# A change to a kernel

A Trainium2 kernel in raw Bass. Each change is traced through the code before it is run; then its result is given, and at the end why.

## The inputs

From the reference program:

~~~python
kernel_name = 'mk_gnn_preln_d1_gnn_r64_e48b2e'
_drawn_inputs = setup_inputs
def setup_inputs(seed: int=0):
    np.random.seed(seed)
    _w = jnp.asarray
    def _rec_inputs():
        import jax
        import jax.numpy as jnp
        _gk = jax.random.key(seed)
        x = -0.0005121 + 1.001 * jax.random.normal(jax.random.fold_in(_gk, 1), (100000, 64), jnp.float32)
        src = jax.random.randint(jax.random.fold_in(_gk, 2), (25000,), 0, 100000, jnp.int32)
        dst = jax.random.randint(jax.random.fold_in(_gk, 3), (25000,), 0, 100000, jnp.int32)
        _o = jnp.argsort(dst, stable=True)
        src = src[_o]
        dst = dst[_o]
        edge_attr_64 = -6.74381e-05 + 0.999835 * jax.random.normal(jax.random.fold_in(_gk, 11), (25000, 64), jnp.float32)
        return (x, src, dst, edge_attr_64)
    x, src, dst, edge_attr_64 = _rec_inputs()
    def _L0_gnn_setup():
        import jax, jax.numpy as jnp
        import numpy as np
        N_NODES = 50000
        N_EDGES = 1250000
        D_NODE = 64
        D_EDGE = 64
        M_OUT = 64
        U_OUT = 64
        key = jax.random.key(seed)
        k1, k2, k3, k4, k5, k6 = jax.random.split(key, 6)
        H = jax.random.normal(k1, (N_NODES, D_NODE), dtype=jnp.float32)
        Xe = jax.random.normal(k2, (N_EDGES, D_EDGE), dtype=jnp.float32)
        id_Xe = jax.random.randint(k3, (2, N_EDGES), 0, N_NODES, dtype=jnp.int64)
        M_W = jax.random.normal(k4, (M_OUT, D_NODE + D_EDGE), dtype=jnp.float32) * 0.05
        M_b = jnp.zeros((M_OUT,), dtype=jnp.float32)
        U_W = jax.random.normal(k5, (U_OUT, D_NODE + M_OUT), dtype=jnp.float32) * 0.05
        U_b = jnp.zeros((U_OUT,), dtype=jnp.float32)
        return {'H': H, 'Xe': Xe, 'id_Xe': id_Xe, 'M_W': M_W, 'M_b': M_b, 'U_W': U_W, 'U_b': U_b}
    _L0_gnn_all = _L0_gnn_setup()
    _L0_gnn_in = {k: v for k, v in _L0_gnn_all.items() if k in ('M_W', 'M_b', 'U_W', 'U_b')}
    del _L0_gnn_all
    return {'x': x, 'src': src, 'dst': dst, 'edge_attr_64': edge_attr_64, 'L0_gnn_M_W': _L0_gnn_in['M_W'], 'L0_gnn_M_b': _L0_gnn_in['M_b'], 'L0_gnn_U_W': _L0_gnn_in['U_W'], 'L0_gnn_U_b': _L0_gnn_in['U_b']}
def setup_inputs(seed=0):
    import zlib
    import numpy as np
    out = dict(_drawn_inputs(seed))
    spreads = {'L0_gnn_M_b': (0.0, 0.741), 'L0_gnn_U_b': (0.0, 0.1)}
    factors = {}
    for name, (base, spread) in spreads.items():
        noise = np.random.default_rng([zlib.crc32(name.encode()), seed]).standard_normal(out[name].shape)
        drawn = base * np.exp(spread * noise) if base else spread * noise
        out[name] = jnp.asarray(drawn.astype(out[name].dtype))
    for name, factor in factors.items():
        out[name] = (out[name] * factor).astype(out[name].dtype)
    return out
~~~

## The kernel

This version passes the check below. Parts that the changes do not touch are left out, as marked.

~~~python
import concourse.bass as bass
from concourse import mybir
from concourse.alu_op_type import AluOpType as ALU
from contextlib import ExitStack
F32 = mybir.dt.float32
I32 = mybir.dt.int32
ACT = mybir.ActivationFunctionType
AX = mybir.AxisListType
P = 128
D = 64
EPS = 1e-5
def gnn_kernel(nc, x, src, dst, edge_attr, M_W, M_b, U_W, U_b, out):
    N = x.shape[0]
    E = src.shape[0]
    G = 8
    GROUP = 2 * P
    CHUNK = G * GROUP
    CHUNKS = N // CHUNK
    HEAD = N - CHUNKS * CHUNK
    HEAD_G = HEAD // GROUP
    HEAD_P = (HEAD - HEAD_G * GROUP) // 2
    R = 2 * G
    HALF = R // 2 * D
    NX = 4
    PAIRS = CHUNKS // 2
    assert CHUNKS % NX == 0 and HEAD % 2 == 0
    J = 8
    BLOCK = P * J
    BLOCKS = -(-E // BLOCK)
    REST_P = (E - (BLOCKS - 1) * BLOCK) // J
    LAG = 3
    assert REST_P * J == E - (BLOCKS - 1) * BLOCK and BLOCKS % 2 == 1 and LAG % 2 == 1
    assert PAIRS - 1 + 2 == BLOCKS and (BLOCKS - LAG - 2) % 2 == 0
    HALF_AT, NODE_AT, YW = 2 * D, 2 * D + 1, 2 * D + 4
    WINDOW = 112
    TILES = -(-E // P)
    FAR = 1 << 20
    FINE = 200
    COARSE = E // FINE
    Q = (CHUNKS + 1) * G // 4
    assert COARSE * FINE == E and COARSE <= P and Q <= P
    ctx = ExitStack()
    with ctx:
        def sb(name, shape, dt=F32):
            return ctx.enter_context(nc.sbuf_tensor(name, shape, dt))
        given = []
        def sem(name, n=0):
            s = ctx.enter_context(nc.semaphore(name))
            if n:
                given.append((s, n))
            return s
        def over(s, n):
            return n + sum(g for t, g in given if t is s)
        messages = nc.dram_tensor("messages", [BLOCKS * BLOCK, YW], F32, kind="Internal").ap()
        table = nc.dram_tensor("table", [(CHUNKS + 1) * CHUNK, D], F32, kind="Internal").ap()
        first_dram = nc.dram_tensor("first_dram", [4 * Q], I32, kind="Internal").ap()
# ... lines 57 to 65 left out
        MH, ME, UH, UZ = range(4)
# ... lines 67 to 88 left out
        unfit_sum = sb("unfit_sum", [P, 1])
        general = sb("general", [1, 1], I32)
        xs = [sb(f"xs{k}", [P, R, D]) for k in range(NX)]
        win = [sb(f"win{k}", [P, G, YW]) for k in range(NX)]
        xc = [sb(f"xc{k}", [P, R, D]) for k in range(2)]
        sq = sb("sq", [P, R, D])
        total = sb("total", [P, R])
        var = sb("var", [P, R])
        dev = sb("dev", [P, R])
        rdev = sb("rdev", [P, R])
        base = sb("base", [P, 1])
        hit = [sb(f"hit{k}", [P, G, P]) for k in range(2)]
        hT = [sb(f"hT{k}", [P, 2, HALF]) for k in range(2)]
        res = [sb(f"res{k}", [P, R, D]) for k in range(2)]
        src_all = sb("src_all", [P, BLOCKS, J], I32)
        dst_all = sb("dst_all", [P, BLOCKS, J], I32)
        half_i = sb("half_i", [P, BLOCKS, J], I32)
        odd_i = sb("odd_i", [P, BLOCKS, J], I32)
        number_all = sb("number_all", [P, BLOCKS, J, 2])
# ... lines 108 to 133 left out
        bank = [ctx.enter_context(nc.psum_tensor(f"bank{k}", [P, 512], F32)) for k in range(8)]
        turned = bank[0:2]
        pre = [bank[2:4], bank[4:6]]
# ... lines 137 to 200 left out
        t_written = sem("t_written")
        x_loaded = [sem(f"x_loaded{k}") for k in range(NX)]
        win_loaded = [sem(f"win_loaded{k}") for k in range(NX)]
        n_total = sem("n_total")
        n_centred = sem("n_centred")
        n_squared = sem("n_squared")
        n_var = sem("n_var", 1)
        n_dev = sem("n_dev")
        n_rdev = sem("n_rdev")
        n_h = sem("n_h")
        n_base = sem("n_base")
        hit_ready = sem("hit_ready")
        n_turned = sem("n_turned", 4)
        hT_ready = sem("hT_ready", 2)
        pre_ready = sem("pre_ready", 8)
        res_ready = sem("res_ready", 4)
        stored = [sem(f"stored{k}", 16) for k in range(2)]
        def node_rows(t, begin):
            return t[bass.ds(begin, CHUNK), :].rearrange("(g p i) d -> p g (i d)", g=G, i=2)
        def by_group(tile):
            return tile[:].rearrange("p (g i) d -> p g (i d)", i=2)
        def spread(stat, n):
            return stat[:].unsqueeze(2).to_broadcast([P, n, D])
        def pair_of(tile, q):
            return tile[:, 2 * q:2 * q + 2, :].rearrange("p i d -> p (i d)")
        def edges(i, m):
            return 2 * i + m, m % 2, i + m // 2
        def chunk(i, m):
            return NX * i + m, m
        def turns(i, m):
            return i + m // NX
        def chunk_begin(i, m):
            return 0 if isinstance(i, int) and NX * i + m == CHUNKS else HEAD + (NX * i + m) * CHUNK
        def wait_alone(engine, s, value):
            engine.wait_ge(s, value)
            engine.sem_inc(went, 1)
        def both_ways(engine, fast, slow):
            engine.wait_ge(general_ready, 1)
            unfits = engine.value_load(general[0:1, 0:1], min_val=0, max_val=1)
            with engine.If(unfits == 0):
                fast()
            with engine.Else():
                slow()
        def blocks_alone(engine, step):
            with engine.Fori(0, (BLOCKS - LAG) // 2) as i:
                for k in range(2):
                    step(*edges(i, LAG + k))
        def pairs(engine, pair, windows):
            def block_of(i, m):
                there = windows and not (isinstance(i, int) and LAG + 2 * i + m // 2 >= BLOCKS)
                return edges(i, LAG + m // 2) if there else None
            pair(0, 0, block_of(0, 0), None, windows)
            loops = (BLOCKS - LAG - 1) // 2
            with engine.Fori(0, loops) as i:
                for m in (2, 4):
                    pair(i, m, block_of(i, m), block_of(i, m - 2), windows)
            for j in range(2 * loops + 1, PAIRS):
                pair(0, 2 * j, block_of(0, 2 * j), block_of(0, 2 * j - 2), windows)
            pair(0, CHUNKS, None, None, windows)
        block = ctx.enter_context(nc.Block())
        @block.sync
        def _(sp):
            for s, n in given:
                sp.sem_inc(s, n)
            def by_edge(dram, b, n, m=P):
                return dram[b * BLOCK:b * BLOCK + n * m * J].rearrange("(b p j) -> p b j", p=m, j=J)
            def load_edges(b, k, t, n=P):
                if t is not None:
                    wait_alone(sp, e_turned, b - 1)
                sp.dma_start(ea[k][:n, :, :], edge_attr[bass.ds(b * BLOCK, n * J), :].rearrange("(p j) d -> p j d", j=J)).then_inc(ea_loaded[k], 16)
# ... lines 271 to 277 left out
            for dram, tile in ((src, src_all), (dst, dst_all)):
                sp.dma_start(tile[:REST_P, BLOCKS - 1:BLOCKS, :], by_edge(dram, BLOCKS - 1, 1, REST_P)).then_inc(index_loaded[1], 16)
            sp.wait_ge(weight_cleared, 1)
            for w, (m, at) in enumerate([(M_W, 0), (M_W, D), (U_W, 0), (U_W, D)]):
# ... lines 282 to 303 left out
            def load_windows(i, m):
                n, _ = chunk(i, m)
                if isinstance(i, int) and n == CHUNKS:
                    slots = (BLOCKS // 2 + 1, BLOCKS // 2)
                else:
                    slots = i + (m // 2 + 1) // 2 + 1, i + (m // 2 + 2) // 2
                for k in range(2):
                    wait_alone(sp, ys_stored[k], over(ys_stored[k], 16 * slots[k]))
                wait_alone(sp, pre_ready, over(pre_ready, 2 * (n - 3)))
                _, starts = nc.values_load_multi_w_load_instructions(first_row[0:1, bass.ds(n * G, G)], engines=[sp.engine], min_val=0, max_val=E)
                for g in range(G):
                    sp.dma_start(win[m % NX][:WINDOW, g, :], messages[bass.ds(starts[g], WINDOW), :]).then_inc(win_loaded[m % NX], 16)
            def fast():
                def edges_and_windows(i, m, next_block, last):
                    if next_block:
                        b, k, t = next_block
                        load_edges(b, k, t, REST_P if last else P)
                    load_windows(i, m)
                    load_windows(i, m + 1)
                sp.wait_ge(bias_rows, 16 * 2 * NX)
                loops = (BLOCKS - 1 - LAG - 2) // 2 - 1
                edges_and_windows(0, 0, None, False)
# ... lines 326 to 331 left out
                load_windows(0, CHUNKS)
            def slow():
                with sp.Fori(0, (BLOCKS - LAG - 3) // 2 ) as i:
                    for k in range(2):
                        load_edges(*edges(i, LAG + 2 + k))
                for b in range(LAG + 2 + 2 * ((BLOCKS - LAG - 3) // 2), BLOCKS):
                    load_edges(*edges(0, b), REST_P if b == BLOCKS - 1 else P)
                sp.wait_ge(bias_ready, 1)
                for c in range(CHUNKS + 1):
                    sp.dma_start(table[c * CHUNK:(c + 1) * CHUNK, :].rearrange("(p r) d -> p (r d)", p=P), node_bias[:]).then_inc(table_filled, 16)
                sp.wait_ge(ys_stored[0], over(ys_stored[0], 16 * (BLOCKS // 2 + 1)))
                sp.wait_ge(ys_stored[1], over(ys_stored[1], 16 * (BLOCKS // 2)))
                sp.wait_ge(table_filled, 16 * (CHUNKS + 1))
                sp.dma_start(yt[:], messages[0:P, :]).then_inc(y_loaded, 16)
                with sp.Fori(1, TILES) as t:
                    wait_alone(sp, t_written, 16 * t)
                    sp.dma_start(yt[:], messages[bass.ds(t * P, P), :]).then_inc(y_loaded, 16)
                sp.wait_ge(t_written, 16 * TILES)
                sp.wait_ge(bias_rows, 16 * 2 * NX)
                def load_table(i, m):
                    n, _ = chunk(i, m)
                    wait_alone(sp, pre_ready, over(pre_ready, 2 * (n - 3)))
                    sp.dma_start(win[m % NX][:, :, 0:2 * D], node_rows(table, chunk_begin(i, m))).then_inc(win_loaded[m % NX], 16)
                with sp.Fori(0, CHUNKS // NX) as i:
                    for m in range(NX):
                        load_table(i, m)
                load_table(0, CHUNKS)
            both_ways(sp, fast, slow)
        @block.gpsimd
        def _(pool):
            nc.gpsimd.memset(src_all[:], 0).then_inc(index_cleared, 1)
            nc.gpsimd.memset(dst_all[:], FAR).then_inc(index_cleared, 1)
            nc.gpsimd.memset(weight_in[:], 0.0).then_inc(weight_cleared, 1)
            nc.gpsimd.iota(column[:], pattern=[[1, P]], base=0, channel_multiplier=0, allow_small_or_imprecise_dtypes=True).then_inc(const_ready, 1)
            nc.gpsimd.iota(row[:], pattern=[[0, 1]], base=0, channel_multiplier=1, allow_small_or_imprecise_dtypes=True).then_inc(const_ready, 1)
            nc.gpsimd.iota(begin_i[:], pattern=[[GROUP, 5]], base=HEAD, channel_multiplier=4 * GROUP).then_inc(plan_const, 1)
            nc.gpsimd.iota(allowed_i[:], pattern=[[0, 2]], base=0, channel_multiplier=1).then_inc(plan_const, 1)
            def gather(b, k, t, used=True):
                if used:
                    wait_alone(pool, gathered[k], 16 * J * t)
                nc.gpsimd.tensor_copy(src_i[k][:], src_all[:, b, :] if isinstance(b, int) else src_all[:, bass.ds(b, 1), :].rearrange("p b j -> p (b j)")).then_inc(src_ready, 1)
                if used:
                    wait_alone(pool, g_centred, b - 1)
                wait_alone(pool, src_ready, b + 1)
                for j in range(J):
                    pool.indirect_dma_start(out=xg[k][:, j, :], out_offset=None, in_=x[:, :],
                                            in_offset=bass.IndirectOffsetOnAxis(ap=src_i[k][:, j:j + 1], axis=0)).then_inc(gathered[k], 16)
            pool.wait_ge(index_loaded[0], 32)
            gather(*edges(0, 0), False)
            nc.gpsimd.iota(slot[:], pattern=[[P, G], [1, P]], base=0, channel_multiplier=0, allow_small_or_imprecise_dtypes=True).then_inc(const_ready, 1)
            gather(*edges(0, 1), False)
            pool.wait_ge(coarse_ready, 1)
            for s in range(5):
                pool.indirect_dma_start(out=fine[:Q, s, :], out_offset=None, in_=dst.rearrange("(r c) -> r c", c=FINE),
                                        in_offset=bass.IndirectOffsetOnAxis(ap=coarse_i[:Q, s:s + 1], axis=0)).then_inc(fine_loaded, 16)
            gather(*edges(0, 2))
            pool.wait_ge(index_loaded[1], 64)
            with pool.Fori(0, (BLOCKS - LAG) // 2) as i:
                for k in range(2):
                    gather(*edges(i, LAG + k))
            def slow():
                nc.gpsimd.memset(t_old[:], 0.0).then_inc(t_cleared, 1)
                pool.wait_ge(t_cleared, 1)
                with pool.Fori(0, TILES) as t:
                    wait_alone(pool, y_read, t + 1)
                    pool.indirect_dma_start(out=t_old[:], out_offset=None, in_=table[:, :],
                                            in_offset=bass.IndirectOffsetOnAxis(ap=read_i[:], axis=0),
                                            bounds_check=N - 1, oob_is_err=False).then_inc(t_read, 16)
                    wait_alone(pool, t_summed, t + 1)
                    wait_alone(pool, y_write, t + 1)
                    pool.indirect_dma_start(out=table[:, :], out_offset=bass.IndirectOffsetOnAxis(ap=write_i[:], axis=0),
                                            in_=t_new[:], in_offset=None,
                                            bounds_check=N - 1, oob_is_err=False).then_inc(t_written, 16)
            both_ways(pool, lambda: None, slow)
        @block.vector
        def _(dve):
            dve.wait_ge(const_ready, 2)
            nc.vector.tensor_scalar(ident[:], column[:], row[:], None, ALU.is_equal).then_inc(ident_ready, 1)
            nc.vector.memset(eps_t[:], EPS).then_inc(ident_ready, 1)
            nc.vector.memset(ones[:], 1.0).then_inc(ident_ready, 1)
            nc.vector.tensor_scalar(below[:], column[:], row[:], None, ALU.is_lt).then_inc(ident_ready, 1)
            for k in range(2):
                nc.vector.memset(hit[k][:], 1.0).then_inc(ident_ready, 1)
# ... lines 415 to 419 left out
            def step(instruction):
                steps.append(instruction.then_inc(plan_step, 1))
                dve.wait_ge(plan_step, len(steps))
            def number_blocks(b, n):
                part = slice(b, b + n)
                step(nc.vector.tensor_single_scalar(half_i[:, part, :], dst_all[:, part, :], 1, ALU.logical_shift_right))
                step(nc.vector.tensor_single_scalar(odd_i[:, part, :], dst_all[:, part, :], 1, ALU.bitwise_and))
                step(nc.vector.tensor_copy(number_all[:, part, :, 0:1], half_i[:, part, :].unsqueeze(3)))
                step(nc.vector.tensor_copy(number_all[:, part, :, 1:2], dst_all[:, part, :].unsqueeze(3)))
                step(nc.vector.tensor_scalar(side_all[:, part, :, 0:1], odd_i[:, part, :].unsqueeze(3), -1.0, 1.0, ALU.mult, ALU.add))
                step(nc.vector.tensor_copy(side_all[:, part, :, 1:2], odd_i[:, part, :].unsqueeze(3)))
            def edge_centre(b, k, t):
                dve.wait_ge(gathered[k], 16 * J * (t + 1))
                nc.vector.tensor_reduce(total_g[:], xg[k][:], AX.X, ALU.add).then_inc(g_total, 1)
                dve.wait_ge(ys_stored[k], over(ys_stored[k], 16 * t))
                nc.vector.tensor_copy(ys[k][:, :, HALF_AT:NODE_AT + 1], number_all[:, bass.ds(b, 1), :, :].rearrange("p b j c -> p (b j) c")).then_inc(g_number, 1)
                nc.vector.tensor_copy(side[k][:], side_all[:, bass.ds(b, 1), :, :].rearrange("p b j c -> p (b j) c")).then_inc(g_side, 1)
                dve.wait_ge(g_total, b + 1)
                dve.wait_ge(h_turned, over(h_turned, b))
                nc.vector.scalar_tensor_tensor(out=hg[:], in0=spread(total_g, J), scalar=-1.0 / D, in1=xg[k][:],
                                               op0=ALU.mult, op1=ALU.add).then_inc(g_centred, 1)
            def edge_variance(b, k, t):
                dve.wait_ge(g_squared, b + 1)
                nc.vector.tensor_reduce(var_g[:], sqg[:], AX.X, ALU.add).then_inc(g_var, 1)
            def edge_scale(b, k, t):
                dve.wait_ge(g_dev, b + 1)
                nc.vector.reciprocal(rdev_g[:], dev_g[:]).then_inc(g_rdev, 1)
                dve.wait_ge(g_rdev, b + 1)
                nc.vector.tensor_tensor(hg[:], hg[:], spread(rdev_g, J), ALU.mult).then_inc(g_h, 1)
            def edge_norm(b, k, t):
                edge_centre(b, k, t)
                edge_variance(b, k, t)
                edge_scale(b, k, t)
# ... lines 453 to 470 left out
            def plan_end():
# ... lines 472 to 482 left out
                step(nc.vector.tensor_scalar(unfit[:Q, 2:6], wide[:Q], float(WINDOW), None, ALU.is_gt))
                nc.vector.tensor_reduce(unfit_sum[:], unfit[:, 0:6], AX.X, ALU.max).then_inc(unfit_ready, 1)
                dve.wait_ge(unfit_counted, 1)
                nc.vector.tensor_scalar(general[:], pb[0:1, 0:1], 1.0, None, ALU.min).then_inc(general_ready, 1)
            dve.wait_ge(index_loaded[0], 32)
            number_blocks(0, LAG)
# ... lines 489 to 501 left out
            def centre(i, m):
                n, _ = chunk(i, m)
                dve.wait_ge(x_loaded[m % NX], 16 * (turns(i, m) + 1))
                nc.vector.tensor_reduce(total[:], xs[m % NX][:], AX.X, ALU.add).then_inc(n_total, 1)
                dve.wait_ge(n_total, n + 1)
                dve.wait_ge(n_turned, over(n_turned, 2 * n - 2))
                nc.vector.scalar_tensor_tensor(out=xc[m % 2][:], in0=spread(total, R), scalar=-1.0 / D, in1=xs[m % NX][:],
                                               op0=ALU.mult, op1=ALU.add).then_inc(n_centred, 1)
            def find_hits(i, m):
                n, _ = chunk(i, m)
                odd = isinstance(i, int) and n == CHUNKS
                dve.wait_ge(win_loaded[m % NX], 16 * G * (turns(i, m) + 1))
                dve.wait_ge(pre_ready, over(pre_ready, 2 * n - 2))
                dve.wait_ge(n_base, n + 1)
                nc.vector.scalar_tensor_tensor(out=hit[m % 2][:WINDOW], in0=slot[:WINDOW], scalar=0.0 if odd else base[:WINDOW, 0:1],
                                               in1=win[m % NX][:WINDOW, :, HALF_AT:HALF_AT + 1].to_broadcast([WINDOW, G, P]),
                                               op0=ALU.add, op1=ALU.is_equal).then_inc(hit_ready, 1)
                if not odd:
                    dve.wait_ge(hit_ready, n + 1)
                    nc.vector.tensor_scalar(base[:], base[:], float(CHUNK // 2), None, ALU.add).then_inc(n_base, 1)
            def variance(i, m):
                n, _ = chunk(i, m)
                dve.wait_ge(n_squared, n + 1)
                nc.vector.tensor_reduce(var[:], sq[:], AX.X, ALU.add).then_inc(n_var, 1)
            def scale(i, m):
                n, _ = chunk(i, m)
                dve.wait_ge(n_dev, n + 1)
                nc.vector.reciprocal(rdev[:], dev[:]).then_inc(n_rdev, 1)
                dve.wait_ge(n_rdev, n + 1)
                nc.vector.tensor_tensor(xc[m % 2][:], xc[m % 2][:], spread(rdev, R), ALU.mult).then_inc(n_h, 1)
            def finish(i, m):
                n, _ = chunk(i, m)
                dve.wait_ge(stored[m % 2], over(stored[m % 2], 16 * (2 * i + m // 2)))
                for h in range(2):
                    dve.wait_ge(pre_ready, over(pre_ready, 2 * n + h + 1))
                    half = slice(h * G, (h + 1) * G)
                    nc.vector.scalar_tensor_tensor(out=res[m % 2][:, half, :], in0=pre[m % 2][h][:].rearrange("p (r d) -> p r d", d=D),
                                                   scalar=0.0, in1=xs[m % NX][:, half, :], op0=ALU.max, op1=ALU.add).then_inc(res_ready, 1)
            def pair(i, m, b, prev, windows):
                begins = isinstance(i, int) and m == 0
                centre(i, m)
                if b:
                    edge_centre(*b)
                if windows:
                    find_hits(i, m)
                variance(i, m)
                if b:
                    edge_variance(*b)
                if not begins:
                    finish(i, m - 2)
                scale(i, m)
                if b:
                    edge_scale(*b)
                if isinstance(i, int) and m == CHUNKS:
                    finish(i, m - 1)
                    finish(i, m)
                    return
                centre(i, m + 1)
                if windows:
                    find_hits(i, m + 1)
                variance(i, m + 1)
                if not begins:
                    finish(i, m - 1)
                scale(i, m + 1)
            def slow():
                blocks_alone(dve, edge_norm)
                with dve.Fori(0, TILES) as t:
                    dve.wait_ge(y_loaded, 16 * t + 16)
                    nc.vector.tensor_copy(dcol[:], yt[:, NODE_AT:NODE_AT + 1].to_broadcast([P, P])).then_inc(y_cols, 1)
                    nc.vector.tensor_copy(read_i[:], yt[:, NODE_AT:NODE_AT + 1]).then_inc(y_read, 1)
                    dve.wait_ge(y_rows, t + 1)
                    nc.vector.tensor_scalar(same[:], pa[:, 0:P], yt[:, NODE_AT:NODE_AT + 1], None, ALU.is_equal).then_inc(y_same, 1)
                    dve.wait_ge(y_same, t + 1)
                    nc.vector.tensor_tensor(earlier[:], same[:], below[:], ALU.mult).then_inc(y_earlier, 1)
                    dve.wait_ge(y_earlier, t + 1)
                    nc.vector.tensor_reduce(n_before[:], earlier[:], AX.X, ALU.add).then_inc(y_before, 1)
                    dve.wait_ge(y_before, t + 1)
                    nc.vector.tensor_scalar(at_f[:], n_before[:], 0.0, float(FAR), ALU.is_gt, ALU.mult).then_inc(y_at, 1)
                    dve.wait_ge(y_at, t + 1)
                    nc.vector.tensor_tensor(write_i[:], at_f[:], yt[:, NODE_AT:NODE_AT + 1], ALU.add).then_inc(y_write, 1)
                    dve.wait_ge(y_sum, t + 1)
                    dve.wait_ge(t_read, 16 * t + 16)
                    nc.vector.tensor_tensor(t_half[:], pb[:, 0:D], t_old[:], ALU.add).then_inc(t_halfway, 1)
                    dve.wait_ge(t_halfway, t + 1)
                    nc.vector.tensor_tensor(t_new[:], pb[:, D:2 * D], t_half[:], ALU.add).then_inc(t_summed, 1)
                pairs(dve, pair, False)
            both_ways(dve, lambda: pairs(dve, pair, True), slow)
        @block.scalar
        def _(act):
            act.wait_ge(ident_ready, 9)
            act.wait_ge(bias_loaded, 48)
            def edge_square(b, k, t):
                act.wait_ge(g_centred, b + 1)
                nc.scalar.activation(sqg[:], hg[:], ACT.Square, scale=D ** -0.5).then_inc(g_squared, 1)
            def edge_features(b, k, t):
                act.wait_ge(e_turned, b + 1)
                nc.scalar.copy(eaT[:], pa[:, :]).then_inc(eaT_ready, 1)
            def edge_deviation(b, k, t):
                act.wait_ge(g_var, b + 1)
                nc.scalar.activation(dev_g[:], var_g[:], ACT.Sqrt, bias=eps_t[:]).then_inc(g_dev, 1)
            def edge_relu(b, k, t):
                act.wait_ge(h_turned, over(h_turned, b + 1))
                nc.scalar.activation(hgT[:], pa[:, :], ACT.Relu).then_inc(hgT_ready, 1)
            def edge_message(b, k, t):
                act.wait_ge(g_msg, b + 1)
                nc.scalar.activation(msgT[:], pa[:, :], ACT.Relu, bias=msg_bias[:]).then_inc(msgT_ready, 1)
            def edge_rows(b, k, t, s):
                if s == 0:
                    act.wait_ge(g_update, b + 1)
                    act.wait_ge(g_side, b + 1)
                    act.wait_ge(ys_stored[k], over(ys_stored[k], 16 * t))
                for j in range(J):
                    done = nc.scalar.activation(ys[k][:, j, s * D:(s + 1) * D], pb[:, j * D:(j + 1) * D], ACT.Identity, scale=side[k][:, j, s:s + 1])
                done.then_inc(ys_ready, 1)
            def edge_store(b, k, t):
                act.wait_ge(ys_ready, over(ys_ready, 2 * b + 2))
                act.wait_ge(g_number, b + 1)
                act.dma_start(messages[bass.ds(b * BLOCK, BLOCK), :].rearrange("(p j) d -> p j d", j=J), ys[k][:]).then_inc(ys_stored[k], 16)
            def edge_copies(b, k, t):
                for part in (edge_features, edge_square, edge_deviation, edge_relu, edge_message):
                    part(b, k, t)
                for s in range(2):
                    edge_rows(b, k, t, s)
                edge_store(b, k, t)
            for b in range(LAG):
                edge_copies(*edges(0, b))
            def square(i, m):
                n, _ = chunk(i, m)
                act.wait_ge(n_centred, n + 1)
                act.wait_ge(n_var, over(n_var, n))
                nc.scalar.activation(sq[:], xc[m % 2][:], ACT.Square, scale=D ** -0.5).then_inc(n_squared, 1)
            def deviation(i, m):
                n, _ = chunk(i, m)
                act.wait_ge(n_var, over(n_var, n + 1))
                nc.scalar.activation(dev[:], var[:], ACT.Sqrt, bias=eps_t[:]).then_inc(n_dev, 1)
            def relu(i, m):
                n, _ = chunk(i, m)
                act.wait_ge(pre_ready, over(pre_ready, 2 * (n - 1)))
                for h in range(2):
                    act.wait_ge(n_turned, over(n_turned, 2 * n + h + 1))
                    nc.scalar.activation(hT[m % 2][:, h, :], turned[h][:], ACT.Relu).then_inc(hT_ready, 1)
            def store(i, m):
                n, _ = chunk(i, m)
                act.wait_ge(res_ready, over(res_ready, 2 * n + 2))
                act.dma_start(node_rows(out, chunk_begin(i, m)), by_group(res[m % 2])).then_inc(stored[m % 2], 16)
                if not (isinstance(i, int) and n + NX > CHUNKS):
                    act.dma_start(by_group(xs[m % NX]), node_rows(x, chunk_begin(i, m + NX))).then_inc(x_loaded[m % NX], 16)
            def pair(i, m, b, prev, windows):
                begins = isinstance(i, int) and m == 0
                if not begins:
                    relu(i, m - 1)
                if b:
                    edge_features(*b)
                square(i, m)
                if b:
                    edge_square(*b)
                if prev:
                    edge_rows(*prev, 0)
                deviation(i, m)
                if b:
                    edge_deviation(*b)
                if prev:
                    edge_rows(*prev, 1)
                    edge_store(*prev)
                if not begins:
                    store(i, m - 2)
                relu(i, m)
                if isinstance(i, int) and m == CHUNKS:
                    store(i, m - 1)
                    act.wait_ge(res_ready, over(res_ready, 2 * CHUNKS + 2))
                    act.dma_start(out[0:HEAD_G * GROUP, :].rearrange("(g p i) d -> p g (i d)", g=HEAD_G, i=2),
                                  by_group(res[0])[:, 0:HEAD_G, :]).then_inc(stored[0], 16)
                    act.dma_start(out[HEAD_G * GROUP:HEAD, :].rearrange("(p i) d -> p (i d)", i=2),
                                  by_group(res[0])[:HEAD_P, HEAD_G, :]).then_inc(stored[0], 16)
                    act.wait_ge(stored[0], over(stored[0], 16 * (CHUNKS // 2 + 2)))
                    act.wait_ge(stored[1], over(stored[1], 16 * (CHUNKS // 2)))
                    return
                if b:
                    edge_relu(*b)
                square(i, m + 1)
                if b:
                    edge_message(*b)
                deviation(i, m + 1)
                if not begins:
                    store(i, m - 1)
            def slow():
                blocks_alone(act, edge_copies)
                pairs(act, pair, False)
            both_ways(act, lambda: pairs(act, pair, True), slow)
        @block.tensor
        def _(pe):
            pe.wait_ge(ident_ready, 9)
            pe.wait_ge(weight_loaded, 16 * 8)
            for w in range(4):
                last = nc.tensor.transpose(pa[:, w * P:(w + 1) * P], weight_in[:, w, :], ident[:])
            last.then_inc(weight_turned, 1)
            pe.wait_ge(plan_cols, 1)
            nc.tensor.transpose(pb[:, 0:COARSE], dcol[:COARSE, :], ident[:COARSE, :COARSE]).then_inc(plan_turned, 1)
            pe.wait_ge(weight_ready, 1)
            pe.wait_ge(coarse_ready, 1)
            def edge_turn_features(b, k, t):
                pe.wait_ge(ea_loaded[k], 16 * (t + 1))
                pe.wait_ge(msgT_ready, over(msgT_ready, b))
                for q in range(J // 2):
                    done = nc.tensor.transpose(pa[:, q * P:(q + 1) * P], pair_of(ea[k], q), ident[:])
                done.then_inc(e_turned, 1)
            def edge_turn_rows(b, k, t):
                pe.wait_ge(g_h, b + 1)
                pe.wait_ge(eaT_ready, b + 1)
                for q in range(J // 2):
                    done = nc.tensor.transpose(pa[:, q * P:(q + 1) * P], pair_of(hg, q), ident[:])
                done.then_inc(h_turned, 1)
            def edge_message(b, k, t):
                pe.wait_ge(hgT_ready, b + 1)
                nc.tensor.matmul(pa[:, :], weight[:, MH, :], hgT[:], start=True, stop=False)
                nc.tensor.matmul(pa[:, :], weight[:, ME, :], eaT[:], start=False, stop=True).then_inc(g_msg, 1)
            def edge_update(b, k, t):
                pe.wait_ge(msgT_ready, over(msgT_ready, b + 1))
                pe.wait_ge(ys_ready, over(ys_ready, 2 * b))
                for q in range(J // 2):
                    done = nc.tensor.matmul(pb[:, q * P:(q + 1) * P], msgT[:, q * P:(q + 1) * P], weight[:, UZ, :], start=True, stop=True)
                done.then_inc(g_update, 1)
            def edge_products(b, k, t):
                for part in (edge_turn_features, edge_turn_rows, edge_message, edge_update):
                    part(b, k, t)
            edge_products(*edges(0, 0))
            edge_products(*edges(0, 1))
            pe.wait_ge(unfit_ready, 1)
            pe.wait_ge(ys_ready, over(ys_ready, 2 * 2))
            nc.tensor.matmul(pb[0:1, 0:1], unfit_sum[:], ones[:], start=True, stop=True).then_inc(unfit_counted, 1)
            pe.wait_ge(general_ready, 1)
            edge_products(*edges(0, 2))
            def turn_rows(i, m):
                n, _ = chunk(i, m)
                pe.wait_ge(n_h, n + 1)
                for h in range(2):
                    pe.wait_ge(hT_ready, over(hT_ready, 2 * n - 1 + h))
                    for q in range(G // 2):
                        done = nc.tensor.transpose(turned[h][:, q * P:(q + 1) * P], pair_of(xc[m % 2], h * G // 2 + q), ident[:])
                    done.then_inc(n_turned, 1)
            def products(i, m, windows, halves=(0, 1)):
                n, _ = chunk(i, m)
                if windows:
                    pe.wait_ge(hit_ready, n + 1)
                else:
                    pe.wait_ge(win_loaded[m % NX], 16 * (turns(i, m) + 1))
                for h in halves:
                    pe.wait_ge(hT_ready, over(hT_ready, 2 * n + h + 1))
                    pe.wait_ge(res_ready, over(res_ready, 2 * n - 3 + h))
                    for q in range(G // 2):
                        g = h * G // 2 + q
                        part = pre[m % 2][h][:, q * P:(q + 1) * P]
                        nc.tensor.matmul(part, hT[m % 2][:, h, q * P:(q + 1) * P], weight[:, UH, :], start=True, stop=False)
                        if windows:
                            done = nc.tensor.matmul(part, hit[m % 2][:WINDOW + 1, g, :], win[m % NX][:WINDOW + 1, g, 0:2 * D], start=False, stop=True)
                        else:
                            done = nc.tensor.matmul(part, ident[:], win[m % NX][:, g, 0:2 * D], start=False, stop=True)
                    done.then_inc(pre_ready, 1)
            def pair(i, m, b, prev, windows):
                if b:
                    edge_turn_features(*b)
                if not (isinstance(i, int) and m == 0):
                    products(i, m - 1, windows)
                turn_rows(i, m)
                if b:
                    edge_turn_rows(*b)
                products(i, m, windows, (0,))
                if b:
                    edge_message(*b)
                products(i, m, windows, (1,))
                if isinstance(i, int) and m == CHUNKS:
                    return
                if b:
                    edge_update(*b)
                turn_rows(i, m + 1)
            def slow():
                blocks_alone(pe, edge_products)
                with pe.Fori(0, TILES) as t:
                    pe.wait_ge(y_cols, t + 1)
                    nc.tensor.transpose(pa[:, 0:P], dcol[:], ident[:]).then_inc(y_rows, 1)
                    pe.wait_ge(y_same, t + 1)
                    nc.tensor.matmul(pb[:, 0:2 * D], same[:], yt[:, 0:2 * D], start=True, stop=True).then_inc(y_sum, 1)
                pairs(pe, pair, False)
            both_ways(pe, lambda: pairs(pe, pair, True), slow)
_INS = ["x", "src", "dst", "edge_attr_64", "L0_gnn_M_W", "L0_gnn_M_b", "L0_gnn_U_W", "L0_gnn_U_b"]
def kernel(**inputs):
# ... lines 788 to 792 left out
    for name in _INS:
        a = _np.ascontiguousarray(inputs[name])
        arrays[f"in_{name}"] = a
        args.append(nc.dram_tensor(f"in_{name}", a.shape, mybir.dt.from_np(a.dtype), kind="ExternalInput").ap())
    out = nc.dram_tensor("out_dram", inputs["x"].shape, F32, kind="ExternalOutput").ap()
# ... lines 798 to 801 left out
~~~

## The check

Each version is built for the chip and then run in the instruction-level simulator with its race detector on. The run must end, and the outputs must be finite and agree with the reference within bounds. A version can fail by a data race, a semaphore race, a deadlock, NaN or inf, wrong values, a read of memory that it has not written, or a refusal by the build. The simulator fills memory that was never written with NaN and refuses most reads of bytes that still belong to an earlier tile.

## Change 1, to the kernel above

~~~diff
--- before.py
+++ after.py
@@ -95,7 +95,7 @@
         total = sb("total", [P, R])
         var = sb("var", [P, R])
         dev = sb("dev", [P, R])
-        rdev = sb("rdev", [P, R])
+        rdev = [sb(f"rdev{k}", [P, R]) for k in range(2)]
         base = sb("base", [P, 1])
         hit = [sb(f"hit{k}", [P, G, P]) for k in range(2)]
         hT = [sb(f"hT{k}", [P, 2, HALF]) for k in range(2)]
@@ -207,13 +207,15 @@
         n_var = sem("n_var", 1)
         n_dev = sem("n_dev")
         n_rdev = sem("n_rdev")
-        n_h = sem("n_h")
+        n_h = sem("n_h", 2)
         n_base = sem("n_base")
         hit_ready = sem("hit_ready")
         n_turned = sem("n_turned", 4)
         hT_ready = sem("hT_ready", 2)
         pre_ready = sem("pre_ready", 8)
-        res_ready = sem("res_ready", 4)
+        relu_ready = sem("relu_ready", 2)
+        res_ready = [sem("res_ready0", 2), sem("res_ready1")]
+        pre_read = [res_ready[0], relu_ready]
         stored = [sem(f"stored{k}", 16) for k in range(2)]
         def node_rows(t, begin):
             return t[bass.ds(begin, CHUNK), :].rearrange("(g p i) d -> p g (i d)", g=G, i=2)
@@ -229,6 +231,8 @@
             return NX * i + m, m
         def turns(i, m):
             return i + m // NX
+        def before(i, m):
+            return 2 * i + m // 2
         def chunk_begin(i, m):
             return 0 if isinstance(i, int) and NX * i + m == CHUNKS else HEAD + (NX * i + m) * CHUNK
         def wait_alone(engine, s, value):
@@ -366,16 +370,20 @@
             nc.gpsimd.iota(row[:], pattern=[[0, 1]], base=0, channel_multiplier=1, allow_small_or_imprecise_dtypes=True).then_inc(const_ready, 1)
             nc.gpsimd.iota(begin_i[:], pattern=[[GROUP, 5]], base=HEAD, channel_multiplier=4 * GROUP).then_inc(plan_const, 1)
             nc.gpsimd.iota(allowed_i[:], pattern=[[0, 2]], base=0, channel_multiplier=1).then_inc(plan_const, 1)
-            def gather(b, k, t, used=True):
+            def gather_begin(b, k, t, used=True):
                 if used:
                     wait_alone(pool, gathered[k], 16 * J * t)
                 nc.gpsimd.tensor_copy(src_i[k][:], src_all[:, b, :] if isinstance(b, int) else src_all[:, bass.ds(b, 1), :].rearrange("p b j -> p (b j)")).then_inc(src_ready, 1)
                 if used:
                     wait_alone(pool, g_centred, b - 1)
                 wait_alone(pool, src_ready, b + 1)
-                for j in range(J):
+            def gather_rows(b, k, t, columns=range(J)):
+                for j in columns:
                     pool.indirect_dma_start(out=xg[k][:, j, :], out_offset=None, in_=x[:, :],
                                             in_offset=bass.IndirectOffsetOnAxis(ap=src_i[k][:, j:j + 1], axis=0)).then_inc(gathered[k], 16)
+            def gather(b, k, t, used=True):
+                gather_begin(b, k, t, used)
+                gather_rows(b, k, t)
             pool.wait_ge(index_loaded[0], 32)
             gather(*edges(0, 0), False)
             nc.gpsimd.iota(slot[:], pattern=[[P, G], [1, P]], base=0, channel_multiplier=0, allow_small_or_imprecise_dtypes=True).then_inc(const_ready, 1)
@@ -386,10 +394,37 @@
                                         in_offset=bass.IndirectOffsetOnAxis(ap=coarse_i[:Q, s:s + 1], axis=0)).then_inc(fine_loaded, 16)
             gather(*edges(0, 2))
             pool.wait_ge(index_loaded[1], 64)
-            with pool.Fori(0, (BLOCKS - LAG) // 2) as i:
-                for k in range(2):
-                    gather(*edges(i, LAG + k))
+            gather(*edges(0, LAG))
+            def scale(i, m):
+                n, _ = chunk(i, m)
+                pool.wait_ge(n_rdev, n + 1)
+                nc.gpsimd.tensor_tensor(xc[m % 2][:], xc[m % 2][:], spread(rdev[m % 2], R), ALU.mult).then_inc(n_h, 1)
+            def add_rows(i, m):
+                for h in range(2):
+                    half = slice(h * G, (h + 1) * G)
+                    pool.wait_ge(relu_ready, over(relu_ready, 2 * before(i, m) + h + 1))
+                    nc.gpsimd.tensor_tensor(res[m % 2][:, half, :], res[m % 2][:, half, :], xs[m % NX][:, half, :], ALU.add).then_inc(res_ready[1], 1)
+            def pair(i, m, b, prev, windows):
+                if b and not (isinstance(i, int) and b[0] == BLOCKS - 1):
+                    later = edges(i, LAG + 1 + m // 2)
+                    gather_begin(*later)
+                    gather_rows(*later, range(J // 2))
+                else:
+                    later = None
+                scale(i, m)
+                if not (isinstance(i, int) and m == 0):
+                    add_rows(i, m - 1)
+                if isinstance(i, int) and m == CHUNKS:
+                    return
+                if later:
+                    gather_rows(*later, range(J // 2, J))
+                scale(i, m + 1)
             def slow():
+                alone = BLOCKS - LAG - 1
+                with pool.Fori(0, alone // 2) as i:
+                    for k in range(2):
+                        gather(*edges(i, LAG + 1 + k))
+                gather(*edges(0, BLOCKS - 1))
                 nc.gpsimd.memset(t_old[:], 0.0).then_inc(t_cleared, 1)
                 pool.wait_ge(t_cleared, 1)
                 with pool.Fori(0, TILES) as t:
@@ -402,7 +437,8 @@
                     pool.indirect_dma_start(out=table[:, :], out_offset=bass.IndirectOffsetOnAxis(ap=write_i[:], axis=0),
                                             in_=t_new[:], in_offset=None,
                                             bounds_check=N - 1, oob_is_err=False).then_inc(t_written, 16)
-            both_ways(pool, lambda: None, slow)
+                pairs(pool, pair, False)
+            both_ways(pool, lambda: pairs(pool, pair, True), slow)
         @block.vector
         def _(dve):
             dve.wait_ge(const_ready, 2)
@@ -523,46 +559,41 @@
                 n, _ = chunk(i, m)
                 dve.wait_ge(n_squared, n + 1)
                 nc.vector.tensor_reduce(var[:], sq[:], AX.X, ALU.add).then_inc(n_var, 1)
-            def scale(i, m):
+            def inverse(i, m):
                 n, _ = chunk(i, m)
                 dve.wait_ge(n_dev, n + 1)
-                nc.vector.reciprocal(rdev[:], dev[:]).then_inc(n_rdev, 1)
-                dve.wait_ge(n_rdev, n + 1)
-                nc.vector.tensor_tensor(xc[m % 2][:], xc[m % 2][:], spread(rdev, R), ALU.mult).then_inc(n_h, 1)
+                dve.wait_ge(n_h, over(n_h, n - 1))
+                nc.vector.reciprocal(rdev[m % 2][:], dev[:]).then_inc(n_rdev, 1)
             def finish(i, m):
                 n, _ = chunk(i, m)
-                dve.wait_ge(stored[m % 2], over(stored[m % 2], 16 * (2 * i + m // 2)))
+                dve.wait_ge(stored[0], over(stored[0], 16 * before(i, m)))
                 for h in range(2):
                     dve.wait_ge(pre_ready, over(pre_ready, 2 * n + h + 1))
                     half = slice(h * G, (h + 1) * G)
-                    nc.vector.scalar_tensor_tensor(out=res[m % 2][:, half, :], in0=pre[m % 2][h][:].rearrange("p (r d) -> p r d", d=D),
-                                                   scalar=0.0, in1=xs[m % NX][:, half, :], op0=ALU.max, op1=ALU.add).then_inc(res_ready, 1)
+                    nc.vector.scalar_tensor_tensor(out=res[0][:, half, :], in0=pre[0][h][:].rearrange("p (r d) -> p r d", d=D),
+                                                   scalar=0.0, in1=xs[m % NX][:, half, :], op0=ALU.max, op1=ALU.add).then_inc(res_ready[0], 1)
             def pair(i, m, b, prev, windows):
-                begins = isinstance(i, int) and m == 0
                 centre(i, m)
                 if b:
                     edge_centre(*b)
+                variance(i, m)
                 if windows:
                     find_hits(i, m)
-                variance(i, m)
                 if b:
                     edge_variance(*b)
-                if not begins:
+                inverse(i, m)
+                if not (isinstance(i, int) and m == 0):
                     finish(i, m - 2)
-                scale(i, m)
                 if b:
                     edge_scale(*b)
                 if isinstance(i, int) and m == CHUNKS:
-                    finish(i, m - 1)
                     finish(i, m)
                     return
                 centre(i, m + 1)
                 if windows:
                     find_hits(i, m + 1)
                 variance(i, m + 1)
-                if not begins:
-                    finish(i, m - 1)
-                scale(i, m + 1)
+                inverse(i, m + 1)
             def slow():
                 blocks_alone(dve, edge_norm)
                 with dve.Fori(0, TILES) as t:
@@ -640,9 +671,15 @@
                 for h in range(2):
                     act.wait_ge(n_turned, over(n_turned, 2 * n + h + 1))
                     nc.scalar.activation(hT[m % 2][:, h, :], turned[h][:], ACT.Relu).then_inc(hT_ready, 1)
+            def last_relu(i, m):
+                n, _ = chunk(i, m)
+                act.wait_ge(stored[1], over(stored[1], 16 * before(i, m)))
+                for h in range(2):
+                    act.wait_ge(pre_ready, over(pre_ready, 2 * n + h + 1))
+                    nc.scalar.activation(res[1][:, h * G:(h + 1) * G, :], pre[1][h][:].rearrange("p (r d) -> p r d", d=D), ACT.Relu).then_inc(relu_ready, 1)
             def store(i, m):
                 n, _ = chunk(i, m)
-                act.wait_ge(res_ready, over(res_ready, 2 * n + 2))
+                act.wait_ge(res_ready[m % 2], over(res_ready[m % 2], 2 * before(i, m) + 2))
                 act.dma_start(node_rows(out, chunk_begin(i, m)), by_group(res[m % 2])).then_inc(stored[m % 2], 16)
                 if not (isinstance(i, int) and n + NX > CHUNKS):
                     act.dma_start(by_group(xs[m % NX]), node_rows(x, chunk_begin(i, m + NX))).then_inc(x_loaded[m % NX], 16)
@@ -664,11 +701,12 @@
                     edge_rows(*prev, 1)
                     edge_store(*prev)
                 if not begins:
+                    last_relu(i, m - 1)
                     store(i, m - 2)
                 relu(i, m)
                 if isinstance(i, int) and m == CHUNKS:
                     store(i, m - 1)
-                    act.wait_ge(res_ready, over(res_ready, 2 * CHUNKS + 2))
+                    act.wait_ge(res_ready[0], over(res_ready[0], 2 * (CHUNKS // 2) + 2))
                     act.dma_start(out[0:HEAD_G * GROUP, :].rearrange("(g p i) d -> p g (i d)", g=HEAD_G, i=2),
                                   by_group(res[0])[:, 0:HEAD_G, :]).then_inc(stored[0], 16)
                     act.dma_start(out[HEAD_G * GROUP:HEAD, :].rearrange("(p i) d -> p (i d)", i=2),
@@ -747,7 +785,7 @@
                     pe.wait_ge(win_loaded[m % NX], 16 * (turns(i, m) + 1))
                 for h in halves:
                     pe.wait_ge(hT_ready, over(hT_ready, 2 * n + h + 1))
-                    pe.wait_ge(res_ready, over(res_ready, 2 * n - 3 + h))
+                    pe.wait_ge(pre_read[m % 2], over(pre_read[m % 2], 2 * before(i, m) - 1 + h))
                     for q in range(G // 2):
                         g = h * G // 2 + q
                         part = pre[m % 2][h][:, q * P:(q + 1) * P]
~~~

### Trace

1. Hunks in order.
 - `rdev` becomes two tiles.
 - `n_h` gets a head start of 2; `res_ready` splits in two; `relu_ready` (start 2) and `pre_read` are new.
 - `before(i, m)` is added.
 - Pool: `gather` splits into `gather_begin` and `gather_rows`; the gather loop moves into `pair` and `slow`; `scale` and `add_rows` are new, on `xc`, `rdev`, `res[1]`, `xs`.
 - Vector: `scale` becomes `inverse`; `finish` covers even chunks only, on `pre[0]` and `res[0]`; `variance` goes ahead of `find_hits`.
 - Scalar: `last_relu` reads `pre[1]` and writes `res[1]`; the `store` waits change.
 - Tensor: `products` waits on `pre_read[m % 2]`.

2. Sizes: CHUNKS = 48, BLOCKS = 25, LAG = 3, loops = 10. `pairs` runs m = 0, then n = 4i+2 and 4i+4 up to 40, then 42, 44, 46 and 48. The new `rdev` tile costs 64 bytes per partition, so space is no concern.

3. Gathers: does every block arrive? Blocks 0 to 3 are gathered before the branch. Pair 0 has b = 3 and gathers 4. In the loop, m = 2 has b = 2i+4 and gathers 2i+5; m = 4 gathers 2i+6, which is 24 at i = 9. Pair 42 has b = 24 and gathers nothing. In `slow`, alone = 21, so the loop gathers 4 to 23 and then 24. `gather_begin` for block 4 waits `g_centred` >= 3, which block 2 supplies. The second half of block 4's rows is issued after `scale(0, 0)`, and that needs only `inverse(0)`. Vector reaches `inverse(0)` without block 4, so there is no cycle here.

4. Is `rdev[k]` overwritten too soon? `inverse` waits `over(n_h, n - 1)`. For n = 2 that is 2+1 = 3, one scale done, which is `scale(0)`, the reader of `rdev[0]`. For n = 47 it is 48, so 46 scales are done, the last being 45. For n = 0 and 1 the values 1 and 2 are met by the head start. This consumer counts correctly.

5. Is `dev` safe now that Vector no longer waits on `n_rdev`? `deviation(n+1)` waits for `n_var` from `variance(n+1)`, which stands behind the reciprocal on the Vector queue. The Trainium skill's PSUM page describes the Vector queue as strict FIFO, and its Vector page says the next op ordinarily starts after the pipe drains. The write also follows `square(n+1)` on Scalar. This gives no firm fault.

6. Counts on `pre_read`: the wait is head start 2 plus 2·before − 1 + h. For n = 3, h = 0 it is 2+2−1 = 3, so one `last_relu` half of chunk 1 is done, the half about to be overwritten. For n = 48, h = 1 it is 2+48 = 50, so 48 halves of `finish` are done, chunks 0 to 46. Both are exact.

7. Counts on `res[1]`: `last_relu` for n = 1 waits `stored[1]` >= 16, the head start; for n = 3 it waits 32, after `store(1)`. `add_rows` for n = 1, h = 0 waits `relu_ready` >= 3. `store(1)` waits `res_ready[1]` >= 2, with no head start on it. `store(47)` waits 48, the total from 24 odd chunks. Pool touches only SBUF here, which is legal; PSUM is read by Scalar and Vector. `xs` of an odd chunk is reloaded after `add_rows`, which follows `centre` through `n_rdev`, `n_h`, `n_turned` and `hT_ready` only if those links hold.

8. Which other waits read `n_h`, whose origin moved? The printed consumer on the tensor engine is in `turn_rows`: `pe.wait_ge(n_h, n + 1)`. No hunk touches it. It does not use `over`, whereas `sp.sem_inc(s, n)` now adds 2 to `n_h` at the start.

9. Values by hand. For n = 0 the wait is `n_h` >= 1, already met by the 2 from the sync engine. For n = 1 it is >= 2, also met. For n = 2 it is >= 3, met once `scale(0)` has finished. For n = 20 it is >= 21, meaning 19 scales, chunks 0 to 18. For n = 48 it is >= 49, meaning 47 scales, chunks 0 to 46. In each case the transposes may begin two scales early.

10. Does another wait hold `turn_rows` back? The remaining one is `hT_ready` at `over(hT_ready, 2 * n - 1 + h)`, which for n = 0 is 1 and 2, the head start. It concerns the `turned` banks, not `xc`. Before it, `edge_turn_features` waits on `ea_loaded` and `msgT_ready`, about block 3's attributes and block 2's message. None depends on `centre(0)` or `scale(0)`.

11. So the transpose reads `pair_of(xc[0], ...)` while Vector's `scalar_tensor_tensor` in `centre(0)` and Pool's `tensor_tensor` in `scale(0)` write the same bytes, with no chain between the read and either write. For n = 2, `n_h` = 3 says only that chunk 0 was scaled; `centre(2)` waits for `n_turned` of chunk 0, and neither it nor `scale(2)` precedes the transpose by any semaphore.

12. Is it instead a semaphore race? Pool's first increment follows `n_rdev`, which follows `inverse(0)`, which waits `n_h` >= 1 and so follows the head start. The increments are therefore ordered, and the value 1 can come only from the head start. The wait is well defined but means the wrong thing. The fault lies in the data.

13. Weighing: the unordered read of `xc` against the Vector and Pool writes exists on every schedule, from chunk 0. Its consequences would be centred but unscaled rows (wrong values), or NaN if `xc[0]` is still unwritten when read. The detector is expected to object to the access pair before any output is compared. A stall is unlikely, since the early wait only loosens the order. The forecast is a data race on `xc[0]`.

Verdict before the run: it fails with a data race (chance of passing: 3 in 100).

### Result

The version failed with a data race.

~~~text
RaceCondition: Single-core race (core 0)
READ(xc0) without proper synchronization with prior op WRITE(xc0) which is DVE instruction #72, but this READ is only synchronized with DVE instructions through #70.
Prior Instruction I-3685 : DVE TensorScalarPtr wait:S[n_turned]>=2 out=[dt.float32@xc0_set:[[1024, 128], [1, 1024]]] in=[dt.float32@total_set:[[16, 128], [1, 16], [0, 64]], -0.015625, dt.float32@xs0_set:[[1024, 128], [1, 1024]]] op0=AluOpType.mult reverse0=False op1=AluOpType.add reverse1=False apply_transpose=False is_tensor_scalar_addr=False is_scalar_tensor_tensor=True is_tensor_tensor_scan=False negate_second_output=False  update:S[n_centred]++1
Current Instruction I-5621 :  PE Matmult wait:S[hT_ready]>=1 out=[dt.float32@bank0_set:[[512, 128], [1, 128]]] in=[dt.float32@ident_set:[[128, 128], [1, 128]], dt.float32@xc0_set:[[1024, 128], [1, 128]]] start_tensor_calc=True stop_tensor_calc=True is_transpose=True tile_size=(128, 128) tile_position=(0, 0) 
~~~

## Trying a fix

Steps 8 to 11 found it: in `turn_rows`, `pe.wait_ge(n_h, n + 1)` omits the head start of 2. The PE transpose I-5621 reads `xc0` ordered only through DVE #70, before the `centre` write #72 (I-3685). The wait must use `over(n_h, n + 1)`; no other printed wait on a changed semaphore omits it.

~~~diff
--- before.py
+++ after.py
@@ -772,5 +772,5 @@
             def turn_rows(i, m):
                 n, _ = chunk(i, m)
-                pe.wait_ge(n_h, n + 1)
+                pe.wait_ge(n_h, over(n_h, n + 1))
                 for h in range(2):
                     pe.wait_ge(hT_ready, over(hT_ready, 2 * n - 1 + h))
~~~

Chunk 0 now waits for 3 and chunk 48 for 51, so `scale(n)` has finished before its rows are transposed; `n_rdev` puts `centre(n)` before that. Pool makes 49 increments on top of 2, so the last count is reachable. The stricter wait could expose a cycle, but Pool's first gathers need only block 2's centring, and `inverse` trails by two chunks. A second fault in the moved gathers or in `last_relu` remains the main risk, and a modest one. Chance of passing: 87 in 100.

The patched version passed the check.

The run confirms the one-line cure: `over(n_h, n + 1)` adds no more order than the old count asked for, and it keeps the Pool split and the head start that `inverse` uses. The patched version was not run on a chip. The forecast's "Pool's first gathers need only block 2's centring" is too narrow: `gather_begin` for block 4 also waits for `gathered[0]` >= 256 and `src_ready` >= 5.

## Why change 1 failed

A wait that is meant for a given number of later increments must add the semaphore's head start to that number; the rule comes from the code, in `over` and `sp.sem_inc(s, n)`. Before the change `n_h` had no head start, so the bare `n + 1` counted exactly the scales that the transposes need. A chip could be harmed too, since in the failing version no semaphore holds the transpose back from unwritten or unscaled rows (not run).

The trace in hindsight. The forecast was right, and steps 8 to 11 decided it. The message shows the race reported ahead of any value comparison, which step 13 left as an expectation.

Two clauses are false, and neither bore on the forecast. Step 7 lets the order of `add_rows` behind `centre` depend on `n_h`, `n_turned` and `hT_ready`. Yet `scale` of the same chunk stands earlier on Pool and waits `n_rdev` >= n + 1, which `inverse` gives only after that chunk's centring, squaring and variance. That order holds in the failing version too. Step 9 says "In each case the transposes may begin two scales early"; chunk 0 needs one scale in all, so there it is one.

Step 5 left the `dev` overwrite without a firm finding; the patched version has the same lines there, so the checker accepts them, though that settles nothing about a chip.

To carry over. When a change gives a semaphore a head start, check every wait on it on every engine, including lines the diff leaves alone. Put the first chunk's numbers in and ask whether the head start alone meets the wait.
